# A change to a kernel

A Trainium2 kernel in raw Bass. Each change is traced through the code before it is run; then its result is given, and at the end why.

## The inputs

From the reference program:

~~~python
kernel_name = 'mk_seq_preln_d4_jaxref_r8_82fd76'
~~~

The reference program's inputs, by name, type and shape:

~~~text
L0_attn_x: float32 [2, 1024, 256]
L0_attn_Wq: float32 [256, 256]
L0_attn_bq: float32 [256]
L0_attn_Wk: float32 [256, 256]
L0_attn_bk: float32 [256]
L0_attn_Wv: float32 [256, 256]
L0_attn_bv: float32 [256]
L0_attn_Wo: float32 [256, 256]
L0_attn_bo: float32 [256]
L0_ffn_in_gamma: float32 [256]
L0_ffn_in_beta: float32 [256]
L0_ffn_agg_w: float32 [256, 256]
L0_ffn_agg_b: float32 [256]
L0_ffn_pn_gamma: float32 [256]
L0_ffn_pn_beta: float32 [256]
L0_ffn_d1_w: float32 [256, 1024]
L0_ffn_d1_b: float32 [1024]
L0_ffn_d2_w: float32 [1024, 256]
L0_ffn_d2_b: float32 [256]
L0_ffn_bc_w: float32 [256, 256]
L0_ffn_bc_b: float32 [256]
L0_ffn_gate_w: float32 [256, 256]
L0_ffn_gate_b: float32 [256]
L0_ffn_out_gamma: float32 [256]
L0_ffn_out_beta: float32 [256]
L1_attn_Wq: bfloat16 [4, 256, 256]
L1_attn_bq: bfloat16 [4, 256]
L1_attn_Wk: bfloat16 [4, 256, 256]
L1_attn_bk: bfloat16 [4, 256]
L1_attn_Wv: bfloat16 [4, 256, 256]
L1_attn_bv: bfloat16 [4, 256]
L1_attn_Wo: bfloat16 [4, 256, 256]
L1_attn_bo: bfloat16 [4, 256]
L1_ffn_w_norm: float32 [256]
L1_ffn_w_router: float32 [256, 32]
L1_ffn_w_gate: float32 [32, 256, 176]
L1_ffn_w_up: float32 [32, 256, 176]
L1_ffn_w_down: float32 [32, 176, 256]
L1_ffn_sw_gate: float32 [256, 704]
L1_ffn_sw_up: float32 [256, 704]
L1_ffn_sw_down: float32 [704, 256]
L1_ffn_w_shared_gate: float32 [256, 1]
L2_attn_ln_w: float32 [256]
L2_attn_ln_b: float32 [256]
L2_attn_in_proj_w: float32 [1288, 256]
L2_attn_dt_bias: float32 [8]
L2_attn_A_log: float32 [8]
L2_attn_Dp: float32 [8]
L2_attn_norm_w: float32 [512]
L2_attn_out_proj_w: float32 [256, 512]
L2_attn_fc1_w: float32 [1024, 256]
L2_attn_fc1_b: float32 [1024]
L2_attn_fc2_w: float32 [256, 1024]
L2_attn_fc2_b: float32 [256]
L2_ffn_gate_w: float32 [8, 256]
L2_ffn_expert_gate: float32 [8, 176, 256]
L2_ffn_expert_up: float32 [8, 176, 256]
L2_ffn_expert_down: float32 [8, 256, 176]
L2_ffn_shared_gate: float32 [352, 256]
L2_ffn_shared_up: float32 [352, 256]
L2_ffn_shared_down: float32 [256, 352]
L3_attn_w_qkvz: float32 [8192, 256]
L3_attn_w_ba: float32 [64, 256]
L3_attn_conv_w: float32 [6144, 1, 4]
L3_attn_A_log: float32 [32]
L3_attn_dt_bias: float32 [32]
L3_attn_norm_weight: float32 [64]
L3_attn_w_out: float32 [256, 2048]
L3_ffn_w_gate_up: float32 [2048, 256]
L3_ffn_w_proj: float32 [256, 1024]
~~~

## The kernel

This version passes the check below. Parts that the changes do not touch are left out, as marked.

~~~python
import numpy as np
from contextlib import ExitStack
import concourse.bass as bass
from concourse import mybir
FIRST_STAGE, LAST_STAGE = 0, 7
F32 = mybir.dt.float32
BF16 = mybir.dt.bfloat16
I32 = mybir.dt.int32
U32 = mybir.dt.uint32
ALU = mybir.AluOpType
ACT = mybir.ActivationFunctionType
AX = mybir.AxisListType
P = 128
B, S, H = 2, 1024, 256
T = B * S
NT = T // P
KC = H // P
# ... lines 18 to 21 left out
        sb = lambda name, shape, dt=F32: es.enter_context(nc.sbuf_tensor(name, shape, dt))
# ... lines 23 to 34 left out
        self.core, self.nc, self.tag, self.es, self.sems = core, core.nc, tag, ExitStack(), []
# ... lines 36 to 44 left out
    def sb(self, name, shape, dt=F32):
        return self.es.enter_context(self.nc.sbuf_tensor(f"{self.tag}_{name}", shape, dt))
    def sem(self, name):
        self.sems.append(self.nc.alloc_semaphore(f"{self.tag}_{name}"))
        return self.sems[-1]
# ... lines 50 to 57 left out
        block = ph.block()
        piece = lambda i: range(i * NT // PIECES, (i + 1) * NT // PIECES)
        @block.sync
        def _(sp):
            for i in range(PIECES):
                t0, t1 = piece(i).start, piece(i).stop
                sp.dma_start(core.x[:, t0:t1, :], core.dram["x"][:, t0:t1, :]).then_inc(loaded[i], 16)
        @block.vector
        def _(dve):
            for i in range(PIECES):
                dve.wait_ge(loaded[i], 16)
                for t in piece(i):
                    measure(core, dve, t)
        @block.gpsimd
        def _(pool):
            pool.memset(core.ident[:], 0.0).then_inc(filled, 1)
            pool.memset(core.ones[:], 1.0)
            for i, v in enumerate((1e-5, 1e-6, float(np.finfo(np.float32).eps), 1.0)):
                pool.memset(core.eps[:, i:i + 1], v)
            pool.wait_ge(filled, 1)
            pool.affine_select(out=core.ident[:], in_=core.ident[:], compare_op=ALU.not_equal, fill=1.0,
                               base=0, pattern=[[-1, P]], channel_multiplier=1).then_inc(shaped, 1)
            pool.wait_ge(shaped, 1)
# ... lines 81 to 87 left out
        h_ready, turned, copied = ph.sem("h"), ph.sem("turned"), ph.sem("copied")
        block = ph.block()
        @block.vector
        def _(dve):
            for t in range(NT):
                dve.bn_aggr(mv[:, t, :], core.stats[:, t, :]).then_inc(mv_ready, 1)
            dve.wait_ge(std_ready, 1)
            dve.reciprocal(rstd[:], std[:]).then_inc(rstd_ready, 1)
            dve.wait_ge(rstd_ready, 1)
            for t in range(NT):
                dve.tensor_scalar(core.h[:, t, :], core.x[:, t, :], mv[:, t, 0:1], rstd[:, t:t + 1],
                                  ALU.subtract, ALU.mult).then_inc(h_ready, 1)
        @block.scalar
        def _(act):
            act.wait_ge(mv_ready, NT)
            act.activation(std[:], mv[:, :, 1], ACT.Sqrt, bias=core.eps[:, 0:1]).then_inc(std_ready, 1)
            for u in range(NT // 2):
                act.wait_ge(turned, u + 1)
                act.activation(core.hT[:, :, u * 2 * P:(u + 1) * 2 * P],
                               core.ps[:, u % 4, :].rearrange("p (k n) -> p k n", k=KC), ACT.Copy).then_inc(copied, 1)
        @block.tensor
        def _(pe):
            for u in range(NT // 2):
                if u >= 4:
                    pe.wait_ge(copied, u - 3)
                pe.wait_ge(h_ready, 2 * u + 2)
                for k in range(KC):
                    for j in range(2):
                        c = k * 2 * P + j * P
                        last = pe.transpose(core.ps[:, u % 4, c:c + P], core.h[:, 2 * u + j, k * P:(k + 1) * P],
                                            core.ident[:])
                last.then_inc(turned, 1)
# ... lines 120 to 124 left out
def attention0(core):
    nc, ps, hT, dram = core.nc, core.ps, core.hT, core.dram
    with Phase(core, "a0") as ph:
        wqk = ph.sb("wqk", [P, HF0, KC, 4, P])
        wv, bv = ph.sb("wv", [P, KC, H]), ph.sb("bv", [P, H])
# ... lines 130 to 152 left out
        block = ph.block()
# ... lines 154 to 196 left out
        def _(sp):
            sp.dma_start(wqk[:, 0], dram["a0_wqk"][:, 0]).then_inc(wload0, 16)
            for dst, name in ((bqk, "a0_bqk"), (cos, "a0_cos"), (sin, "a0_sin"), (par, "a0_par")):
                sp.dma_start(dst[:], dram[name]).then_inc(const, 16)
            sp.dma_start(wqk[:, 1], dram["a0_wqk"][:, 1]).then_inc(wload1, 16)
            sp.dma_start(wv[:], dram["a0_wv"]).then_inc(wvload, 16)
            for dst, name in ((bv, "a0_bv"), (gather, "a0_gather"), (spread, "a0_spread"), (pick, "a0_pick"), (wo, "a0_wo")):
                sp.dma_start(dst[:], dram[name]).then_inc(const2, 16)
        @block.gpsimd
        def _(pool):
# ... lines 207 to 215 left out
            pool.affine_select(out=causalT[:], in_=causalT[:], compare_op=ALU.is_ge, fill=-1.0e30, base=0,
                               pattern=[[1, P]], channel_multiplier=-1).then_inc(idb, 1)
# ... lines 218 to 408 left out
        def _(dve):
# ... lines 410 to 464 left out
            def turned(u):
# ... lines 466 to 540 left out
    def __init__(self, eng, sem, base=0):
        self.eng, self.sem, self.base, self.n = eng, sem, base, 0
# ... lines 543 to 549 left out
def thought0(core):
    nc, ps, hT, dram = core.nc, core.ps, core.hT, core.dram
    with Phase(core, "f0") as ph:
# ... lines 553 to 570 left out
        block = ph.block()
        HALF = NT // B
# ... lines 573 to 576 left out
        over = lambda v: v.unsqueeze(1).broadcast_to([P, KC, B])
        @block.sync
        def _(sp):
            for dst, name in ((cols, "f0_cols"), (agg, "f0_agg"), (gate_w, "f0_gate_w")):
                sp.dma_start(dst[:], dram[name]).then_inc(load_first, 16)
            for dst, name in ((d1, "f0_d1"), (d2, "f0_d2"), (bc, "f0_bc"), (bc_b, "f0_bc_b"), (gate_b, "f0_row_gate_b"), (out_g, "f0_row_g"), (out_b, "f0_row_b")):
                src = dram[name]
                if name.startswith("f0_row"):
                    src = src.broadcast_to([P, H])
                sp.dma_start(dst[:], src).then_inc(load, 16)
# ... lines 587 to 744 left out
        def _(pool):
            pool.wait_ge(load, 16 * 7)
            for n in range(NT):
                pool.tensor_tensor(core.x[:, n, :], core.x[:, n, :], out_b[:], ALU.add)
            for n in range(NT):
                pool.wait_ge(gated, n + 1)
                pool.tensor_tensor(gate[:, n, :], gate[:, n, :], gate_b[:], ALU.add).then_inc(biased, 1)
            pool.wait_ge(bc_ready, 1)
            own = Chain(pool, pool_own)
            for b in range(B):
                for n in range(b * HALF, b * HALF + ON_POOL):
                    pool.wait_ge(sig, n // 4 + 1)
                    own.link(pool.tensor_tensor(o[:, n, :], gate[:, n, :], bcast[:, b, :], ALU.mult))
                    pool.tensor_tensor(o[:, n, :], o[:, n, :], core.h[:, n, :], ALU.add).then_inc(o_ready, 1)
# ... lines 759 to 774 left out
def attention1(core):
    nc, ps, hT, dram = core.nc, core.ps, core.hT, core.dram
    with Phase(core, "a1") as ph:
# ... lines 778 to 792 left out
        block = ph.block()
# ... lines 794 to 798 left out
        def _(sp):
            sp.dma_start(b16[:, 0:LAYERS1], dram["a1_b"]).then_inc(load0, 16)
            sp.dma_start(w16[:, 0], dram["a1_w"][:, 0]).then_inc(load0, 16)
            sp.dma_start(w16[:, 1:LAYERS1], dram["a1_w"][:, 1:]).then_inc(load, 16)
            ternary.transfers(sp)
# ... lines 804 to 935 left out
        def _(dve):
# ... lines 937 to 944 left out
            def layer(l, s):
# ... lines 946 to 960 left out
                for n in range(NT):
                    top, neg, row = nmax[:, n % 2:n % 2 + 1], nbias[:, n % 2:n % 2 + 1], rowc[:, n:n + 1]
# ... lines 963 to 1001 left out
SC = len(SM)
EG = 4
DROPPED = float(1 << 20)
def experts1(core):
    nc = core.nc
    with Phase(core, "m1") as outer:
        wv = outer.sb("wv", [P, TOP1, NT])
        gidx = outer.sb("gidx", [P, TOP1, NT], I32)
        rows_in = nc.dram_tensor("m1_rows_in", [E1 * CAP1, H], F32).ap()
        rows_out = nc.dram_tensor("m1_rows_out", [E1 * CAP1, H], F32).ap()
        sgu, sd = outer.sb("sgu", [P, KC, 2, FS1]), outer.sb("sd", [P, SC, H])
        sgate = outer.sb("sgate", [P, NT])
        wgu, wd = outer.sb("wgu", [P, 2, EG, KC, 2 * F1]), outer.sb("wd", [FH1, 2, EG, 2, H])
# ... lines 1015 to 1045 left out
def route1(core, rows_in, wv, gidx, sgu, sd, sgate, wgu, wd):
    nc, ps, hT, dram, x1 = core.nc, core.ps, core.hT, core.dram, core.h
    with Phase(core, "r1") as ph:
        wn, wr = ph.sb("wn", [P, H]), ph.sb("wr", [P, KC, E1 + 1])
        before, base = ph.sb("before", [P, P]), ph.sb("base", [P, E1])
        four_t, zero = ph.sb("four_t", [P, NT]), ph.sb("zero", [P, 2048])
# ... lines 1052 to 1063 left out
        silu, hid = ph.sb("silu", [P, 3, BANK]), ph.sb("hid", [P, 2, SC, BANK])
# ... lines 1065 to 1069 left out
        block = ph.block()
        NTB = T // BANK
        HALF = NT // 2
# ... lines 1073 to 1075 left out
        def _(sp):
            sp.dma_start(wn[:], dram["m1_wn"].broadcast_to([P, H])).then_inc(load, 16)
            for dst, name in ((wr, "m1_wr"), (sgu, "m1_sgu"), (sd, "m1_sd")):
                sp.dma_start(dst[:], dram[name]).then_inc(load, 16)
            sp.wait_ge(zeroed, 1)
            for i in range(4):
                sp.dma_start(rows_in.rearrange("(p r) n -> p (r n)", p=P)[:, i * 2048:(i + 1) * 2048],
                             zero[:]).then_inc(zero_put, 16)
            for g in range(2):
                sp.dma_start(wgu[:, g], dram["m1_wgu"][g].rearrange("p e k n -> p (e k n)")).then_inc(groups, 16)
                sp.dma_start(wd[:, g], dram["m1_wd"][g].rearrange("p e k n -> p (e k n)")).then_inc(groups, 16)
            sp.wait_ge(groups, 16 * 4)
        @block.gpsimd
        def _(pool):
# ... lines 1090 to 1092 left out
            pool.iota(base[:], pattern=[[CAP1, E1]], base=0, channel_multiplier=0,
                      allow_small_or_imprecise_dtypes=True).then_inc(consts, 1)
            pool.iota(four_t[:], pattern=[[TOP1, NT]], base=0, channel_multiplier=0,
                      allow_small_or_imprecise_dtypes=True).then_inc(consts, 1)
            pool.wait_ge(consts, 4)
            pool.affine_select(out=before[:], in_=before[:], compare_op=ALU.is_gt, fill=0.0, base=0,
                               pattern=[[1, P]], channel_multiplier=-1).then_inc(consts, 1)
# ... lines 1100 to 1103 left out
            for r in range(TOP1):
                pool.wait_ge(routed, r + 1)
                for t in range(NT):
                    pool.indirect_dma_start(out=rows_in, out_offset=bass.IndirectOffsetOnAxis(ap=sidx[:, r, t:t + 1], axis=0),
                                            in_=x1[:, t, :], in_offset=None, bounds_check=E1 * CAP1 - 1,
                                            oob_is_err=False).then_inc(scattered, 16)
# ... lines 1110 to 1227 left out
def expert_rows1(core, rows_in, rows_out, wgu, wd):
    nc, ps, dram = core.nc, core.ps, core.dram
    with Phase(core, "e1") as ph:
        xe, xeT = ph.sb("xe", [P, 2, EG, H]), ph.sb("xeT", [P, EG, KC, P])
        silu, hid = ph.sb("silu", [FH1, EG, 2, P]), ph.sb("hid", [FH1, EG, 2, P])
# ... lines 1233 to 1235 left out
        turned, xT_ready, gu, silu_ready, hid_ready, down, y_ready = (
            ph.sem(n) for n in ("turned", "xT", "gu", "silu", "hid", "down", "y"))
        block = ph.block()
        NG = E1 // EG
        xin = rows_in.rearrange("(g e p) n -> g p e n", e=EG, p=P)
        yout = rows_out.rearrange("(g e p) n -> g p e n", e=EG, p=P)
        @block.sync
        def _(sp):
            def one(ap, g, dims):
                return ap[bass.ds(g, 1)].rearrange(f"o p {dims} -> (o p) {dims}")
            for s in range(2):
                sp.dma_start(xe[:, s], one(xin, s, "e n")).then_inc(loaded[s], 16)
            with sp.Fori(1, NG // 2) as i:
                for s in range(2):
                    g = 2 * i + s
                    sp.wait_ge(down, g - 1)
                    sp.dma_start(wgu[:, s], one(dram["m1_wgu"], g, "e k n")).then_inc(loaded[s], 16)
                    sp.dma_start(wd[:, s], one(dram["m1_wd"], g, "e k n")).then_inc(loaded[s], 16)
                    sp.dma_start(xe[:, s], one(xin, g, "e n")).then_inc(loaded[s], 16)
# ... lines 1255 to 1303 left out
        def _(dve):
            with dve.Fori(0, NG // 2) as i:
                for s in range(2):
                    n = 2 * i + s
                    for b in range(2):
                        dve.wait_ge(turned, 2 * n + b + 1)
                        dve.tensor_copy(xeT[:, 2 * b:2 * b + 2].rearrange("p e k n -> p (e k n)"), ps[:, b, :]).then_inc(xT_ready, 1)
                    for e in range(EG):
                        dve.wait_ge(silu_ready, EG * n + e + 1)
                        dve.tensor_tensor(hid[:, e, :, :], ps[0:FH1, 2 + e, 2 * P:4 * P].rearrange("p (q n) -> p q n", q=2),
                                          silu[:, e, :, :], ALU.mult).then_inc(hid_ready, 1)
def combine1(core, rows_out, wv, gidx, sgu, sd, sgate):
    nc, ps = core.nc, core.ps
    RING = 8
    with Phase(core, "c1") as ph:
        row = ph.sb("row", [P, RING, H])
        silu, hid = ph.sb("silu", [P, 3, BANK]), ph.sb("hid", [P, 2, SC, BANK])
        fetched = [ph.sem(f"fetched{i}") for i in range(RING)]
        added, gu, silu_ready, hid_ready, down, x_added = (ph.sem(n) for n in ("added", "gu", "silu", "hid", "down", "x_added"))
        block = ph.block()
# ... lines 1324 to 1326 left out
        def _(pool):
            for n in range(NT * TOP1):
                t, r = n // TOP1, n % TOP1
                if n >= RING:
                    pool.wait_ge(added, n - RING + 1)
                pool.indirect_dma_start(out=row[:, n % RING, :], out_offset=None, in_=rows_out,
                                        in_offset=bass.IndirectOffsetOnAxis(ap=gidx[:, r, t:t + 1], axis=0),
                                        bounds_check=E1 * CAP1 - 1, oob_is_err=False).then_inc(fetched[n % RING], 16)
        @block.tensor
        def _(pe):
            shared_rows(pe, core, blocks, sgu, sd, hid, gu, hid_ready, down, x_added)
        @block.scalar
        def _(act):
            shared_silu(act, core, silu, gu, hid_ready, silu_ready)
        @block.vector
        def _(dve):
            def add_rows(t):
                for r in range(TOP1):
                    n = t * TOP1 + r
                    dve.wait_ge(fetched[n % RING], 16 * (n // RING + 1))
# ... lines 1347 to 1354 left out
            for b, tb in enumerate(blocks):
# ... lines 1356 to 1361 left out
                for j in range(4):
                    t = 4 * tb + j
                    dve.wait_ge(down, 2 * b + j // 2 + 1)
# ... lines 1365 to 1371 left out
def layout_experts1(a):
    g = lambda n: a["L1_ffn_" + n]
    gate, up = (g(n).reshape(E1 // EG, EG, KC, P, F1).transpose(0, 3, 1, 2, 4) for n in ("w_gate", "w_up"))
    sd = np.zeros((P, SC, H), np.float32)
# ... lines 1376 to 1391 left out
def affine_norm2(core):
    nc, ps, dram, h = core.nc, core.ps, core.dram, core.h
    with Phase(core, "n2") as ph:
# ... lines 1395 to 1397 left out
        load, stat, aggr, std_ready, own_dve, x_h, h_ready, turned, copied = (
            ph.sem(n) for n in ("load", "stat", "aggr", "std", "own_dve", "x_h", "h", "turned", "copied"))
        block = ph.block()
        @block.sync
        def _(sp):
            sp.dma_start(w[:], dram["s2_ln_w"]).then_inc(load, 16)
            sp.dma_start(b[:], dram["s2_ln_b"]).then_inc(load, 16)
        @block.gpsimd
        def _(pool):
            for t in range(NT):
                pool.tensor_tensor(core.x[:, t, :], core.x[:, t, :], h[:, t, :], ALU.add).then_inc(x_h, 1)
        @block.vector
        def _(dve):
            own = Chain(dve, own_dve)
            for t in range(NT):
                dve.bn_stats(stats[:, t, :], h[:, t, :]).then_inc(stat, 1)
            for t in range(NT):
                dve.wait_ge(stat, t + 1)
                dve.bn_aggr(mv[:, t, :], stats[:, t, :]).then_inc(aggr, 1)
            dve.wait_ge(std_ready, 1)
            own.link(dve.reciprocal(rstd[:], std[:]))
            for t in range(NT):
                dve.wait_ge(x_h, t + 1)
                dve.tensor_scalar(h[:, t, :], h[:, t, :], mv[:, t, 0:1], rstd[:, t:t + 1], ALU.subtract,
                                  ALU.mult).then_inc(h_ready, 1)
        @block.scalar
        def _(act):
            act.wait_ge(aggr, NT)
            act.activation(std[:], mv[:, :, 1], ACT.Sqrt, bias=core.eps[:, 0:1]).then_inc(std_ready, 1)
            act.wait_ge(load, 32)
            for u in range(NT // 2):
                act.wait_ge(turned, u + 1)
                for k in range(KC):
                    last = act.activation(core.hT[:, k, u * 2 * P:(u + 1) * 2 * P], ps[:, u % 4, k * 2 * P:(k + 1) * 2 * P], ACT.Identity,
                                          bias=b[:, k:k + 1], scale=w[:, k:k + 1])
                last.then_inc(copied, 1)
        @block.tensor
        def _(pe):
            for u in range(NT // 2):
                if u >= 4:
                    pe.wait_ge(copied, u - 3)
                pe.wait_ge(h_ready, 2 * u + 2)
                for k in range(KC):
                    for j in range(2):
                        c = k * 2 * P + j * P
                        last = pe.transpose(ps[:, u % 4, c:c + P], h[:, 2 * u + j, k * P:(k + 1) * P], core.ident[:])
                last.then_inc(turned, 1)
def scan_mlp2(core):
    nc, ps, hT, dram = core.nc, core.ps, core.hT, core.dram
    with Phase(core, "c2") as ph:
# ... lines 1448 to 1456 left out
        upto, after = ph.sb("upto", [P, P]), ph.sb("after", [P, P])
# ... lines 1458 to 1467 left out
        hid = core.h[:].rearrange("p t n -> p (t n)").rearrange("p (a m n) -> p a m n", a=2, m=MC2)
        (load_tok, load, load_mlp, const, tokp, tok_r, dt_e, dt_r, dA_r, bcp, bc_r, gp, g_r, own_dve, seg_in, segp,
         dec_e, cbp, m_r, x_r, xp_r, intra, interp, upd, inter_r, st_r, y_r, y2_r, ss_r, sd_r, na_r,
         ring_p, evicted, out_p, x_added, biased, op_r) = (ph.sem(n) for n in (
# ... lines 1472 to 1474 left out
        block = ph.block()
        SEG, CB, RING, INTRA, INTER, UPD, OUT = 0, 1, (2, 3), 4, 5, 6, 7
        order = [b * NQ + c for c in range(NQ) for b in range(B)]
# ... lines 1478 to 1494 left out
        def _(sp):
            sp.dma_start(wtok[:], dram["s2_wtok"]).then_inc(load_tok, 16)
            sp.dma_start(dtb[:], dram["s2_dtb"].broadcast_to([P, NH2])).then_inc(load_tok, 16)
            for dst, name in ((wbc, "s2_wbc"), (wz, "s2_wz")):
                sp.dma_start(dst[:], dram[name]).then_inc(load, 16)
            for dst, name, n in ((na, "s2_alog", NH2), (dp, "s2_dp", NH2)):
                sp.dma_start(dst[:], dram[name].broadcast_to([P, n])).then_inc(load, 16)
            sp.dma_start(b2[:], dram["s2_b2"].broadcast_to([P, H])).then_inc(load_mlp, 16)
            for dst, name in ((f1, "s2_f1"), (b1, "s2_b1"), (op, "s2_op"), (nw, "s2_nw"), (f2, "s2_f2")):
                sp.dma_start(dst[:], dram[name]).then_inc(load_mlp, 16)
        @block.gpsimd
        def _(pool):
# ... lines 1507 to 1513 left out
            pool.affine_select(out=upto[:], in_=upto[:], compare_op=ALU.is_ge, fill=0.0, base=0,
                               pattern=[[1, P]], channel_multiplier=-1).then_inc(const, 1)
            pool.affine_select(out=after[:], in_=after[:], compare_op=ALU.is_gt, fill=0.0, base=0,
                               pattern=[[-1, P]], channel_multiplier=1).then_inc(const, 1)
            pool.affine_select(out=notyet[:], in_=notyet[:], compare_op=ALU.is_ge, fill=-1.0e30, base=0,
                               pattern=[[0, 4], [1, P]], channel_multiplier=-1).then_inc(const, 1)
# ... lines 1520 to 1527 left out
            for n, t in enumerate(order):
                s = n % 2
                if n >= 2:
                    pool.wait_ge(y_r, n - 1)
# ... lines 1532 to 1541 left out
        def _(pe):
# ... lines 1543 to 1620 left out
            def within(n):
                s = n % 2
                pe.wait_ge(m_r, 2 * n + 2)
                if n >= 1:
                    pe.wait_ge(y_r, n)
# ... lines 1626 to 1690 left out
        def _(act):
# ... lines 1692 to 1724 left out
            def turn_copy(n):
# ... lines 1726 to 1728 left out
                act.activation(yT[:, n % 3, :], ps[:, bank("turn", n), :], ACT.Copy).then_inc(evicted, 1)
# ... lines 1730 to 1737 left out
            for t in range(NT):
                act.wait_ge(tokp, t + 1)
                act.activation(tok[:, t, :], ps[:, t % 4, 0:2 * P], ACT.Copy).then_inc(tok_r, 1)
# ... lines 1741 to 1776 left out
        def _(dve):
# ... lines 1778 to 1837 left out
            for i in range(NT + 2):
# ... lines 1839 to 1858 left out
                if i < NT:
# ... lines 1860 to 1866 left out
                    dve.tensor_tensor(y[:, s, :], ps[:, INTRA, :], inter[:, s, :], ALU.add).then_inc(y_r, 1)
                    dve.wait_ge(y_r, n + 1)
# ... lines 1869 to 1877 left out
def layout_mixer2(a):
# ... lines 1879 to 1881 left out
    tokw = np.concatenate([x, bm, dt]).T
    c = cm.reshape(KV2, J2, N2, H).transpose(1, 0, 2, 3).reshape(J2, P, H)
    wbc = np.concatenate([bm[None], c]).transpose(2, 0, 1)
    return {"s2_ln_w": as_cols(g("ln_w")), "s2_ln_b": as_cols(g("ln_b")), "s2_wtok": k_major(tokw), "s2_wz": k_major(z.T),
            "s2_wbc": wbc.reshape(KC, P, 1 + J2, P).transpose(1, 0, 2, 3), "s2_dtb": g("dt_bias")[None], "s2_alog": g("A_log")[None],
            "s2_dp": g("Dp")[None], "s2_nw": as_cols(g("norm_w")), "s2_op": k_major(g("out_proj_w").T),
            "s2_f1": k_major(g("fc1_w").T), "s2_b1": as_cols(g("fc1_b")), "s2_f2": k_major(g("fc2_w").T),
            "s2_b2": g("fc2_b")[None]}
E2, I2, SH2 = 8, 176, 352
TOP2 = 2
SM2 = [min(P, SH2 - c) for c in range(0, SH2, P)]
SC2 = len(SM2)
# ... lines 1894 to 1912 stand in the diff
        pe.wait_ge(hid_r, n - 2)
    for s in range(2):
        for k in range(KC):
            last = pe.matmul(core.ps[0:m, 2 * (n % 3) + s, :], sgu[:, k, s, c * P:c * P + m], core.hT[:, k, tb * BANK:(tb + 1) * BANK],
                             start=(k == 0), stop=(k == KC - 1))
    last.then_inc(gu, 1)
def shared_down2(pe, core, b, sd, hid, hid_r, down, x_added):
    pe.wait_ge(hid_r, (b + 1) * SC2)
    for j in range(4):
        if b >= 1 and j % 2 == 0:
            pe.wait_ge(x_added, 4 * b + j - 2)
        for c in range(SC2):
            last = pe.matmul(core.ps[:, 6 + j // 2, (j % 2) * H:(j % 2 + 1) * H], hid[0:SM2[c], b, c, j * P:(j + 1) * P], sd[0:SM2[c], c, :],
                             start=(c == 0), stop=(c == SC2 - 1))
        if j % 2:
            last.then_inc(down, 1)
def shared_silu2(act, core, silu, gu, hid_r, silu_r):
    for n in range(2 * SC2):
        m = SM2[n % SC2]
        act.wait_ge(gu, n + 1)
# ... lines 1933 to 1942 stand in the diff
        pad = 2 * E2
        lmax, lsum, linv = ph.sb("lmax", [P, NT]), ph.sb("lsum", [P, NT]), ph.sb("linv", [P, NT])
        ex, prob, left = ph.sb("ex", [P, NT, E2]), ph.sb("prob", [P, NT, pad]), ph.sb("left", [P, NT, pad])
        top = ph.sb("top", [P, NT, 8])
        mask, cnt, pos = ph.sb("mask", [P, NT, E2]), ph.sb("cnt", [P, NT, E2]), ph.sb("pos", [P, NT, E2])
        offs, prod, got = ph.sb("offs", [P, NT + 1, E2]), ph.sb("prod", [P, NT, E2]), ph.sb("got", [P, TOP2, NT])
        over, passed = ph.sb("over", [P, E2, NT]), ph.sb("passed", [P, TILES2, E2])
# ... lines 1950 to 1958 stand in the diff
        LOG, CNT = 7, 6
        @block.sync
        def _(sp):
            sp.dma_start(wr[:], dram["e2_wr"]).then_inc(load_r, 16)
# ... lines 1963 to 1969 stand in the diff
                sp.dma_start(wd[:, e], dram["e2_ed"][e]).then_inc(experts, 16)
            sp.wait_ge(experts, 16 * 2 * E2)
        @block.gpsimd
        def _(pool):
            pool.memset(zero[:], 0.0).then_inc(zeroed, 1)
            pool.memset(before[:], 1.0).then_inc(consts, 1)
            pool.memset(prob[:], 2.0).then_inc(consts, 1)
            pool.iota(two_t[:], pattern=[[TOP2, NT]], base=0, channel_multiplier=0,
                      allow_small_or_imprecise_dtypes=True).then_inc(consts, 1)
            pool.iota(steps[:], pattern=[[P, NT]], base=0, channel_multiplier=0,
                      allow_small_or_imprecise_dtypes=True).then_inc(consts, 1)
            pool.iota(tiles[:], pattern=[[1, TILES2]], base=0, channel_multiplier=0,
                      allow_small_or_imprecise_dtypes=True).then_inc(consts, 1)
# ... lines 1983 to 1994 stand in the diff
        def _(pe):
            pe.wait_ge(load_r, 16)
            for t in range(NT):
                for k in range(KC):
                    last = pe.matmul(ps[:, LOG, t * E2:(t + 1) * E2], hT[:, k, t * P:(t + 1) * P], wr[:, k, :], start=(k == 0),
                                     stop=(k == KC - 1))
            last.then_inc(logit, 1)
            pe.wait_ge(load, 16 * 2)
            for c in range(SC2 - 1):
                shared_up2(pe, core, 0, c, 0, sgu, gu, hid_r)
            pe.wait_ge(mask_r, 1)
            pe.wait_ge(consts, 6)
            flat = mask[:].rearrange("p t e -> p (t e)")
            pe.matmul(ps[:, CNT, 0:NT * E2], before[:], flat, start=True, stop=True)
            pe.matmul(ps[:, CNT, NT * E2:2 * NT * E2], core.ones[:], flat, start=True, stop=True).then_inc(counted, 1)
            shared_up2(pe, core, 0, SC2 - 1, 0, sgu, gu, hid_r)
            pe.wait_ge(routed, 1)
            shared_down2(pe, core, 0, sd, hid, hid_r, down, x_added)
            for c in range(SC2):
                shared_up2(pe, core, 1, c, 1, sgu, gu, hid_r)
# ... lines 2015 to 2020 stand in the diff
        @block.vector
        def _(dve):
            own = Chain(dve, own_dve)
            dve.wait_ge(logit, 1)
            dve.wait_ge(consts, 6)
            lg = ps[:, LOG, 0:NT * E2].rearrange("p (t e) -> p t e", e=E2)
# ... lines 2027 to 2035 left out
            own.link(dve.memset(top[:, :, TOP2:8], 2.0))
# ... lines 2037 to 2062 left out
            for r in range(TOP2):
                chosen(got[:, r, :], r, pos[:])
                dve.tensor_copy(idx[:, r, :], got[:, r, :]).then_inc(routed, 1)
            own.link(dve.tensor_tensor(passed[:], ends[:].unsqueeze(1).broadcast_to([P, TILES2, E2]),
                                       tiles[:].unsqueeze(2).broadcast_to([P, TILES2, E2]), ALU.is_le))
            own.link(dve.tensor_reduce(owner[:], passed[:], AX.X, ALU.add))
            own.link(dve.tensor_scalar(owner[:], owner[:], float(E2 - 1), None, ALU.min))
            dve.tensor_copy(eid[:], owner[:])
# ... lines 2071 to 2075 left out
            for r in range(TOP2):
                chosen(wv[:, r, :], r, ex[:])
            for b in range(2):
                for c in range(SC2):
                    n, m = b * SC2 + c, SM2[c]
                    dve.wait_ge(silu_r, n + 1)
                    dve.tensor_tensor(hid[0:m, b, c, :], ps[0:m, 2 * (n % 3) + 1, :], silu[0:m, n % 3, :], ALU.mult).then_inc(hid_r, 1)
                for j in range(4):
                    t = 4 * b + j
                    dve.wait_ge(down, 2 * b + j // 2 + 1)
                    dve.tensor_tensor(core.x[:, t, :], ps[:, 6 + j // 2, (j % 2) * H:(j % 2 + 1) * H], core.x[:, t, :],
                                      ALU.add).then_inc(x_added, 1)
def expert_rows2(core, rows_in, rows_out, eid, wgu, wd):
# ... lines 2089 to 2111 stand in the diff
            def turn_in(i):
                s = i % WR
                pe.wait_ge(loaded[s], 16 * (i // WR + 1))
                if i >= 2:
                    pe.wait_ge(xT_r, i - 1)
                for k in range(KC):
                    last = pe.transpose(ps[:, XT + i % 2, k * P:(k + 1) * P], x[:, s, k * P:(k + 1) * P], core.ident[:])
                last.then_inc(turned, 1)
            def gate_up(i):
                e = pe.value_load(eid[0:1, i:i + 1], min_val=0, max_val=E2 - 1)
                pe.wait_ge(xT_r, i + 1)
                if i >= 2:
                    pe.wait_ge(hid_r, i - 1)
                for k in range(KC):
                    last = pe.matmul(ps[:, GU + i % 2, 0:2 * I2], xT[:, i % 2, k, :], wgu[:, bass.ds(e, 1), k, :].rearrange("p o n -> p (o n)"), start=(k == 0), stop=(k == KC - 1))
                last.then_inc(gu, 1)
            def turn_hid(i):
                pe.wait_ge(hid_r, i + 1)
                if i >= 2:
                    pe.wait_ge(hT_r, i - 1)
                for c, m in enumerate(IM2):
                    last = pe.transpose(ps[0:m, HT + i % 2, c * P:(c + 1) * P], hid[:, i % 2, c * P:c * P + m], core.ident[:])
                last.then_inc(hturned, 1)
            def project_down(i):
                e = pe.value_load(eid[0:1, i:i + 1], min_val=0, max_val=E2 - 1)
                pe.wait_ge(hT_r, i + 1)
                if i >= 2:
                    pe.wait_ge(y_r, i - 1)
                for c, m in enumerate(IM2):
                    last = pe.matmul(ps[:, Y + i % 2, 0:H], hidT[0:m, i % 2, c, :], wd[0:m, bass.ds(e, 1), c, :].rearrange("p o n -> p (o n)"), start=(c == 0), stop=(c == IC2E - 1))
                last.then_inc(down, 1)
            turn_in(0)
            for i in range(TILES2 + 2):
                if i + 1 < TILES2:
                    turn_in(i + 1)
                if i < TILES2:
                    gate_up(i)
                if 0 <= i - 1 < TILES2:
                    turn_hid(i - 1)
                if 0 <= i - 2 < TILES2:
                    project_down(i - 2)
        @block.scalar
        def _(act):
            for i in range(TILES2 + 2):
                if i < TILES2:
                    act.wait_ge(gu, i + 1)
                    if i >= 2:
                        act.wait_ge(hid_r, i - 1)
                    act.activation(silu[:, i % 2, :], ps[:, GU + i % 2, 0:I2], ACT.Silu).then_inc(silu_r, 1)
                if i >= 2:
                    n = i - 2
                    act.wait_ge(down, n + 1)
# ... lines 2164 to 2173 stand in the diff
                dve.wait_ge(turned, i + 1)
# ... lines 2175 to 2180 stand in the diff
                    copy_in(i + 1)
                if i < TILES2:
                    dve.wait_ge(silu_r, i + 1)
                    if i >= 2:
                        dve.wait_ge(hturned, i - 1)
                    dve.tensor_tensor(hid[:, i % 2, :], ps[:, GU + i % 2, I2:2 * I2], silu[:, i % 2, :], ALU.mult).then_inc(hid_r, 1)
                if i >= 1:
                    n = i - 1
                    dve.wait_ge(hturned, n + 1)
                    if n >= 2:
                        dve.wait_ge(down, n - 1)
# ... lines 2192 to 2214 stand in the diff
                for c in range(SC2):
                    shared_up2(pe, core, b, c, tb, sgu, gu, hid_r)
                shared_down2(pe, core, b, sd, hid, hid_r, down, x_added)
        @block.scalar
        def _(act):
            shared_silu2(act, core, silu, gu, hid_r, silu_r)
# ... lines 2221 to 2233 stand in the diff
            def inner(b, c):
                n, m = b * SC2 + c, SM2[c]
                dve.wait_ge(silu_r, n + 1)
                dve.tensor_tensor(hid[0:m, b, c, :], ps[0:m, 2 * (n % 3) + 1, :], silu[0:m, n % 3, :], ALU.mult).then_inc(hid_r, 1)
            def add_shared(b, pair):
                for j in (2 * pair, 2 * pair + 1):
                    t = 4 * blocks[b] + j
                    dve.wait_ge(down, 2 * b + pair + 1)
# ... lines 2242 to 2265 left out
            dve.wait_ge(added, TOP2 * NT)
            measure(core, dve, NT - 1)
def layout_experts2(a):
    g = lambda n: a["L2_ffn_" + n]
    sd, ed = np.zeros((P, SC2, H), np.float32), np.zeros((E2, P, IC2E, H), np.float32)
# ... lines 2271 to 2281 left out
HALF = CH3
# ... lines 2283 to 2301 left out
def gates3(core, ct, beta, gl, eg, egr, gcs):
    nc, ps, hT, dram = core.nc, core.ps, core.hT, core.dram
    with Phase(core, "b3") as ph:
        wba, dtb, na = ph.sb("wba", [P, KC, 4 * PAIRS3]), ph.sb("dtb", [4 * PAIRS3, 1]), ph.sb("na", [P, PAIRS3])
        z = ph.sb("z", [4 * PAIRS3, T])
        load, zp, zd, bap, beta_r, va_r, own, mag_r, ln_r, na_r, gl_r, sums, e_r = (
            ph.sem(n) for n in ("load", "zp", "zd", "bap", "beta", "va", "own", "mag", "ln", "na", "gl", "sums", "e"))
        block = ph.block()
# ... lines 2310 to 2319 left out
        def _(sp):
            sp.dma_start(ct[:], dram["d3_const"]).then_inc(load, 16)
            sp.dma_start(wba[:], dram["d3_wba"]).then_inc(load, 16)
            sp.dma_start(dtb[:], dram["d3_dtb"]).then_inc(load, 16)
            for h in range(2):
                sp.dma_start(na[64 * h:64 * h + 64], dram["d3_alog"][h:h + 1].broadcast_to([64, PAIRS3])).then_inc(load, 16)
# ... lines 2326 to 2351 left out
        def _(act):
# ... lines 2353 to 2369 left out
            act.activation(flat(eg), flat(eg), ACT.Copy, scale=-1.0).then_inc(e_r, 1)
# ... lines 2371 to 2392 left out
def heads3(core, ct, beta, gl, eg, egr, gcs):
    nc, ps, hT, dram = core.nc, core.ps, core.hT, core.dram
    with Phase(core, "h3") as ph:
# ... lines 2396 to 2405 left out
        gm, dec, xT, mT, wc, u_, pT, st = (compact(n) for n in ("gm", "dec", "xT", "mT", "wc", "u", "pT", "st"))
# ... lines 2407 to 2424 left out
        (load, wkload, wqload, wvload, wzload, woload, const, proj, ev, pz, zv, cv_d, gm_d, trk, trv, ksq_d, own, sse_d,
         sqv_r, bep_d, k_ev, v_ev, seg, dec_d, db_d, eg_p, egx, qe_d, qsq_d, kk, nt_d, at_d,
         nc_d, nc3_d, xt_d, nq_d, nd_d, sub, xm_d, xd_d, nx, y_d, y4_d, xy, x_d, tt, xtx, uw_p, w_d, u_d, wk, mt_d, pt_d,
         s_p, s_d, loc, o_p, o_d, sqo_d, sqa, ms_p, lnd, rs_d, rz, on_d, y_p, xa) = (ph.sem(n) for n in names)
        block = ph.block()
# ... lines 2430 to 2448 left out
        turned = lambda n: ps[:, n:n + 2, :].rearrange("p a (j n) -> p a j n", n=HALF)
        wide = lambda n: ps[:, n:n + 2, :].rearrange("p a (j w n) -> p a j w n", w=2, n=HALF)
# ... lines 2451 to 2505 left out
        def _(pool):
# ... lines 2507 to 2523 left out
            def solve(f):
# ... lines 2525 to 2530 left out
                for k in range(DB3 - 1):
                    below, left = DB3 - 1 - k, k + 1
                    column = grid(nd)[:, k + 1:DB3, k:k + 1].broadcast_to([P, below, left])
                    row = xb[:, k * DB3:k * DB3 + left].unsqueeze(1).broadcast_to([P, below, left])
# ... lines 2535 to 2539 left out
            def spread(f, p):
                pool.wait_ge(gm_d, 2 * p[0] + 2) if p else pool.wait_ge(xm_d, 2 * f[0] + 2)
                pool.wait_ge(x_d, 2 * f[0] + 2)
                for r in (1, 3):
                    pool.tensor_tensor(xT[quarter(r), :, side(r)], xx[quarter(r), 1, :, :], one(r), ALU.mult).then_inc(xt_d, 1)
# ... lines 2545 to 2564 left out
            def start(f, p):
                pool.tensor_copy(identb[:], core.ident[:]).then_inc(const, 1)
                pool.tensor_copy(notyet[:], ct[:, NOTYET].unsqueeze(1).broadcast_to([P, GC3, HALF])).then_inc(const, 1)
                pool.memset(xT[:], 0.0).then_inc(const, 1)
# ... lines 2569 to 2598 left out
        def _(pe):
            pe.wait_ge(const, 3)
            def hold(sem, value):
                pe.wait_ge(sem, value)
# ... lines 2603 to 3274 left out
        self.core = core
# ... lines 3276 to 3281 left out
        core.t3_q = core.nc.dram_tensor("t3_q", [P, W3], BF16).ap()
# ... lines 3283 to 3316 left out
def ternary3(core):
# ... lines 3318 to 3321 left out
    with Phase(core, "t3") as ph:
        wgu = ph.sb("wgu", [P, KC, 2 * HID3], BF16)
# ... lines 3324 to 3327 left out
        silu, hid, sq = ph.sb("silu", [P, 3, BANK]), ph.sb("hid", [P, MC3, BANK]), ph.sb("sq", [P, 2, MC3, BANK])
# ... lines 3329 to 3332 left out
        idb, turned, copied, split, stored = (ph.sem(n) for n in ("idb", "turned", "copied", "split", "stored"))
        gu, silu_r, hid_r, sq_r, added, ssum, std_r, rinv_r, out_p, x_added, high_r, rest_r, mid_r, low_r = (
            ph.sem(n) for n in ("gu", "silu", "hid", "sq", "added", "ssum", "std", "rinv", "out", "x", "high", "rest", "mid", "low"))
        block = ph.block()
# ... lines 3337 to 3342 left out
        def _(sp):
            for i, load in enumerate(loads):
                piece = slice(i * W3 // PIECES, (i + 1) * W3 // PIECES)
                sp.dma_start(hi[:, piece], core.t3_q[:, piece]).then_inc(load, 16)
            for t in range(0, NT, 2):
                sp.wait_ge(x_added, t + 2)
                sp.dma_start(core.dram["out"][:, t:t + 2, :], core.x[:, t:t + 2, :]).then_inc(stored, 16)
            sp.wait_ge(stored, 16 * NT // 2)
# ... lines 3351 to 3498 left out
        core = Core(nc, es, dram)
# ... lines 3500 to 3523 left out
~~~

## The check

Each version is built for the chip and then run in the instruction-level simulator with its race detector on. The run must end, and the outputs must be finite and agree with the reference within bounds. A version can fail by a data race, a semaphore race, a deadlock, NaN or inf, wrong values, a read of memory that it has not written, or a refusal by the build. The simulator fills memory that was never written with NaN and refuses most reads of bytes that still belong to an earlier tile.

## Change 1, to the kernel above

~~~diff
--- before.py
+++ after.py
@@ -1894,19 +1894,19 @@
 IM2 = [min(P, I2 - c) for c in range(0, I2, P)]
 IC2E = len(IM2)
 TILES2 = TOP2 * NT + E2 - 1
+RW2 = H + 1
 def experts2(core):
     nc = core.nc
     with Phase(core, "e2") as outer:
         wv = outer.sb("wv", [P, TOP2, NT])
-        idx = outer.sb("idx", [P, TOP2, NT], I32)
         eid = outer.sb("eid", [P, TILES2], I32)
-        rows_in = nc.dram_tensor("e2_rows_in", [TILES2 * P, H], F32).ap()
-        rows_out = nc.dram_tensor("e2_rows_out", [TILES2 * P, H], F32).ap()
+        rows_in = nc.dram_tensor("e2_rows_in", [TILES2 * P, RW2], F32).ap()
+        rows_out = nc.dram_tensor("e2_rows_out", [P + TOP2 * T, H], F32).ap()
         sgu, sd = outer.sb("sgu", [P, KC, 2, SH2]), outer.sb("sd", [P, SC2, H])
         wgu, wd = outer.sb("wgu", [P, E2, KC, 2 * I2]), outer.sb("wd", [P, E2, IC2E, H])
-        route2(core, rows_in, wv, idx, eid, sgu, sd, wgu, wd)
+        route2(core, rows_in, wv, eid, sgu, sd, wgu, wd)
         expert_rows2(core, rows_in, rows_out, eid, wgu, wd)
-        combine2(core, rows_out, wv, idx, sgu, sd)
+        combine2(core, rows_out, wv, sgu, sd)
 def shared_up2(pe, core, b, c, tb, sgu, gu, hid_r):
     n, m = b * SC2 + c, SM2[c]
     if n >= 3:
@@ -1933,10 +1933,13 @@
         if n >= 3:
             act.wait_ge(hid_r, n - 2)
         act.activation(silu[0:m, n % 3, :], core.ps[0:m, 2 * (n % 3), :], ACT.Silu).then_inc(silu_r, 1)
-def route2(core, rows_in, wv, idx, eid, sgu, sd, wgu, wd):
+def route2(core, rows_in, wv, eid, sgu, sd, wgu, wd):
     nc, ps, hT, dram = core.nc, core.ps, core.hT, core.dram
-    ZW = TILES2 * H // 4
+    ZN = 3
+    ZW = TILES2 * RW2 // ZN
     with Phase(core, "r2") as ph:
+        idx = ph.sb("idx", [P, TOP2, NT], I32)
+        wide = ph.sb("wide", [P, TOP2, NT, RW2])
         wr = ph.sb("wr", [P, KC, E2])
         before, zero = ph.sb("before", [P, P]), ph.sb("zero", [P, ZW])
         two_t, steps, tiles = ph.sb("two_t", [P, NT]), ph.sb("steps", [P, NT]), ph.sb("tiles", [P, TILES2])
@@ -1950,9 +1953,9 @@
         need, ends, base, owner = ph.sb("need", [P, E2]), ph.sb("ends", [P, E2]), ph.sb("base", [P, E2]), ph.sb("owner", [P, TILES2])
         silu, hid = ph.sb("silu", [P, 3, BANK]), ph.sb("hid", [P, 2, SC2, BANK])
         (load_r, load, zeroed, zero_put, consts, logit, ex_in, ex_r, own_dve, mask_r, counted, routed, scattered, gu, silu_r, hid_r,
-         down, x_added, experts) = (ph.sem(n) for n in (
+         down, x_added, experts, widened) = (ph.sem(n) for n in (
              "load_r", "load", "zeroed", "zero_put", "consts", "logit", "ex_in", "ex", "own_dve", "mask", "counted", "routed",
-             "scattered", "gu", "silu", "hid", "down", "x", "experts"))
+             "scattered", "gu", "silu", "hid", "down", "x", "experts", "widened"))
         block = ph.block()
         NTB = T // BANK
         each = lambda v: v.unsqueeze(2).broadcast_to([P, NT, E2])
@@ -1963,7 +1966,7 @@
             for dst, name in ((sgu, "e2_sgu"), (sd, "e2_sd")):
                 sp.dma_start(dst[:], dram[name]).then_inc(load, 16)
             sp.wait_ge(zeroed, 1)
-            for i in range(4):
+            for i in range(ZN):
                 sp.dma_start(rows_in.rearrange("(p r) n -> p (r n)", p=P)[:, i * ZW:(i + 1) * ZW], zero[:]).then_inc(zero_put, 16)
             for e in range(E2):
                 sp.dma_start(wgu[:, e], dram["e2_egu"][e]).then_inc(experts, 16)
@@ -1983,12 +1986,17 @@
             pool.wait_ge(consts, 5)
             pool.affine_select(out=before[:], in_=before[:], compare_op=ALU.is_gt, fill=0.0, base=0,
                                pattern=[[1, P]], channel_multiplier=-1).then_inc(consts, 1)
-            pool.wait_ge(zero_put, 16 * 4)
+            for r in range(TOP2):
+                pool.iota(wide[:, r, :, H], pattern=[[P, NT]], base=P + r * T, channel_multiplier=1,
+                          allow_small_or_imprecise_dtypes=True).then_inc(consts, 1)
+            pool.wait_ge(zero_put, 16 * ZN)
+            pool.wait_ge(widened, TOP2)
+            pool.wait_ge(consts, 6 + TOP2)
             for r in range(TOP2):
                 pool.wait_ge(routed, r + 1)
                 for t in range(NT):
                     pool.indirect_dma_start(out=rows_in, out_offset=bass.IndirectOffsetOnAxis(ap=idx[:, r, t:t + 1], axis=0),
-                                            in_=core.h[:, t, :], in_offset=None, bounds_check=TILES2 * P - 1,
+                                            in_=wide[:, r, t, :], in_offset=None, bounds_check=TILES2 * P - 1,
                                             oob_is_err=False).then_inc(scattered, 16)
             pool.wait_ge(scattered, 16 * NT * TOP2)
         @block.tensor
@@ -2015,6 +2023,8 @@
             shared_down2(pe, core, 1, sd, hid, hid_r, down, x_added)
         @block.scalar
         def _(act):
+            for r in range(TOP2):
+                act.activation(wide[:, r, :, 0:H], core.h[:], ACT.Copy).then_inc(widened, 1)
             act.wait_ge(ex_in, 1)
             act.activation(ex[:], ex[:], ACT.Exp).then_inc(ex_r, 1)
             shared_silu2(act, core, silu, gu, hid_r, silu_r)
@@ -2089,23 +2099,34 @@
     nc, ps, dram = core.nc, core.ps, core.dram
     WR = 8
     with Phase(core, "g2") as ph:
-        x, xT = ph.sb("x", [P, WR, H]), ph.sb("xT", [P, 2, KC, P])
+        x, xT = ph.sb("x", [P, WR, RW2]), ph.sb("xT", [P, 2, KC, P])
+        dest = ph.sb("dest", [P, TILES2], I32)
         silu, hid, hidT = ph.sb("silu", [P, 2, I2]), ph.sb("hid", [P, 2, I2]), ph.sb("hidT", [P, 2, IC2E, P])
         y = ph.sb("y", [P, WR, H])
         loaded = [ph.sem(f"loaded{i}") for i in range(WR)]
         stored = [ph.sem(f"stored{i}") for i in range(WR)]
-        turned, xT_r, gu, silu_r, hid_r, hturned, hT_r, down, y_r = (
-            ph.sem(n) for n in ("turned", "xT", "gu", "silu", "hid", "hturned", "hidT", "down", "y"))
+        turned, xT_r, gu, silu_r, hid_r, hturned, hT_r, down, y_r, dest_r = (
+            ph.sem(n) for n in ("turned", "xT", "gu", "silu", "hid", "hturned", "hidT", "down", "y", "dest"))
         block = ph.block()
         XT, GU, HT, Y = 0, 2, 4, 6
         xin = rows_in.rearrange("(g p) n -> g p n", p=P)
-        yout = rows_out.rearrange("(g p) n -> g p n", p=P)
+        @block.gpsimd
+        def _(pool):
+            for n in range(TILES2):
+                pool.wait_ge(dest_r, n + 1)
+                pool.wait_ge(y_r, n + 1)
+                pool.indirect_dma_start(out=rows_out, out_offset=bass.IndirectOffsetOnAxis(ap=dest[:, n:n + 1], axis=0),
+                                        in_=y[:, n % WR, :], in_offset=None, bounds_check=P + TOP2 * T - 1,
+                                        oob_is_err=False).then_inc(stored[n % WR], 16)
+            for s in range(WR):
+                pool.wait_ge(stored[s], 16 * len(range(s, TILES2, WR)))
         @block.sync
         def _(sp):
             for i in range(TILES2):
                 s = i % WR
                 if i >= WR:
                     sp.wait_ge(turned, i - WR + 1)
+                    sp.wait_ge(dest_r, i - WR + 1)
                 sp.dma_start(x[:, s], xin[i]).then_inc(loaded[s], 16)
         @block.tensor
         def _(pe):
@@ -2164,10 +2185,6 @@
                     if n >= WR:
                         act.wait_ge(stored[n % WR], 16 * (n // WR))
                     act.activation(y[:, n % WR, :], ps[:, Y + n % 2, 0:H], ACT.Copy).then_inc(y_r, 1)
-                    act.wait_ge(y_r, n + 1)
-                    act.dma_start(yout[n], y[:, n % WR]).then_inc(stored[n % WR], 16)
-            for s in range(WR):
-                act.wait_ge(stored[s], 16 * len(range(s, TILES2, WR)))
         @block.vector
         def _(dve):
             def copy_in(i):
@@ -2175,6 +2192,7 @@
                 if i >= 2:
                     dve.wait_ge(gu, i - 1)
                 dve.tensor_copy(xT[:, i % 2].rearrange("p k n -> p (k n)"), ps[:, XT + i % 2, 0:KC * P]).then_inc(xT_r, 1)
+                dve.tensor_copy(dest[:, i:i + 1], x[:, i % WR, H:H + 1]).then_inc(dest_r, 1)
             copy_in(0)
             for i in range(TILES2 + 1):
                 if i + 1 < TILES2:
@@ -2192,23 +2210,23 @@
                     for c, m in enumerate(IM2):
                         last = dve.tensor_copy(hidT[0:m, n % 2, c, :], ps[0:m, HT + n % 2, c * P:(c + 1) * P])
                     last.then_inc(hT_r, 1)
-def combine2(core, rows_out, wv, idx, sgu, sd):
+def combine2(core, rows_out, wv, sgu, sd):
     nc, ps = core.nc, core.ps
     with Phase(core, "c2m") as ph:
-        row = ph.sb("row", [P, TOP2 * NT, H])
+        row = ph.sb("row", [P, TOP2, NT, H])
         silu, hid = ph.sb("silu", [P, 3, BANK]), ph.sb("hid", [P, 2, SC2, BANK])
-        fetched = [ph.sem(f"fetched{i}") for i in range(NT)]
+        GT = 4
+        fetched = [ph.sem(f"fetched{i}") for i in range(NT // GT)]
         added, gu, silu_r, hid_r, down, x_added = (ph.sem(n) for n in ("added", "gu", "silu", "hid", "down", "x"))
         block = ph.block()
         NTB = T // BANK
         blocks = range(NTB // 2, NTB)
-        @block.gpsimd
-        def _(pool):
-            for t in range(NT):
+        yin = rows_out[P:P + TOP2 * T, :].rearrange("(r t p) n -> r p t n", r=TOP2, p=P)
+        @block.sync
+        def _(sp):
+            for g in range(NT // GT):
                 for r in range(TOP2):
-                    pool.indirect_dma_start(out=row[:, TOP2 * t + r, :], out_offset=None, in_=rows_out,
-                                            in_offset=bass.IndirectOffsetOnAxis(ap=idx[:, r, t:t + 1], axis=0),
-                                            bounds_check=TILES2 * P - 1, oob_is_err=False).then_inc(fetched[t], 16)
+                    sp.dma_start(row[:, r, g * GT:(g + 1) * GT, :], yin[r][:, g * GT:(g + 1) * GT, :]).then_inc(fetched[g], 16)
         @block.tensor
         def _(pe):
             for b, tb in enumerate(blocks):
@@ -2221,13 +2239,13 @@
         @block.vector
         def _(dve):
             def add_rows(t):
-                dve.wait_ge(fetched[t], 16 * TOP2)
+                dve.wait_ge(fetched[t // GT], 16 * TOP2)
                 for r in range(TOP2):
                     if TOP2 * t + r >= 1:
                         dve.wait_ge(added, TOP2 * t + r)
                     if r == 0 and t >= NT // 2:
                         dve.wait_ge(x_added, t - NT // 2 + 1)
-                    dve.scalar_tensor_tensor(out=core.x[:, t, :], in0=row[:, TOP2 * t + r, :], scalar=wv[:, r, t:t + 1],
+                    dve.scalar_tensor_tensor(out=core.x[:, t, :], in0=row[:, r, t, :], scalar=wv[:, r, t:t + 1],
                                              in1=core.x[:, t, :], op0=ALU.mult, op1=ALU.add).then_inc(added, 1)
                     if r == 0 and t >= 1:
                         measure(core, dve, t - 1)
~~~

### Trace

1. The hunks, in order.
- `experts2`: `RW2 = 257`; `rows_in` becomes [TILES2·128, 257], `rows_out` [128 + 2·T, 256]; `idx` leaves the outer phase.
- `route2` head: `ZN = 3`, `ZW = TILES2 * RW2 // ZN`; new SBUF `idx` and `wide` [128, 2, 16, 257].
- New semaphore `widened`.
- SP: three zero DMAs instead of four.
- Pool: two iotas into `wide[:, r, :, H]` raising `consts`; waits on `zero_put`, `widened`, `consts`; the scatter reads `wide`.
- ACT: two copies of `core.h` into `wide[:, r, :, 0:H]`.
- `expert_rows2`: `x` is 257 wide; new `dest` (I32) and `dest_r`; a Pool block scatters `y` by `dest`; SP also waits on `dest_r`.
- ACT: the store, its `y_r` wait and the final `stored` waits are removed.
- DVE `copy_in`: a copy of `x[:, i % WR, H:H + 1]` into `dest`.
- `combine2`: `row` is [128, 2, 16, 256]; four `fetched` semaphores; plain SP loads replace the gathers.
- `add_rows`: waits on `fetched[t // GT]`, reads `row[:, r, t, :]`.

2. Constants and zero fill. NT = 16, T = 2048, TILES2 = 2·16 + 8 − 1 = 39, so `rows_in` has 4992 rows. The view `(p r) n -> p (r n)` gives 39·257 = 10023 elements per partition. ZW = 3341 and 3·3341 = 10023, so slices 0:3341, 3341:6682 and 6682:10023 cover everything, column 256 included. `zero_put` ends at 48, the value of `pool.wait_ge(zero_put, 16 * ZN)`.

3. Does `r2` fit in SBUF? Bytes per partition:
- Core: `x`, `h`, `hT` 16384 each, `ident` and `ones` 512 each: 50176, plus `stats` and `eps`, whose shapes are left out.
- Outer: `wv` 128, `eid` 156, `sgu` 5632, `sd` 3072, `wgu` 22528, `wd` 16384: 47900.
- Phase: `wide` 32896, `zero` 13364, `silu` 6144, `hid` 12288, `idx` 128, `before` 512, `prob` and `left` 2048, `passed` 1248, the other printed tiles about 5050: about 73700.

The sum is about 172000 bytes. The Trainium skill, SBUF — State Buffer, gives about 208 KiB usable, leaving some 40 KB. The Core allocation lines are left out. `g2` grows by under 200 bytes and `row` keeps 32768.

4. Can the new increments of `consts` meet an old wait? The increments are `before` memset 1, `prob` memset 2, three iotas 3 to 5, `affine_select` 6, new iotas 7 and 8. PE and DVE hold `wait_ge(consts, 6)`. All eight come from Pool instructions, the first five fenced by `pool.wait_ge(consts, 5)`. The Trainium skill, GPSIMD Engine Reference, says each Q7 core runs a strict FIFO and an instruction completes once all eight cores are done. It warns that consecutive instructions are no barrier for data one core reads from another's partitions. The iotas read nothing. Each core finishes its share of `affine_select` before its share of the iota, so 6 still marks the `affine_select`. `pool.wait_ge(consts, 6 + TOP2)` asks for 8, the final count.

5. Writers and readers of `wide`. ACT writes columns 0:256 and Pool column 256: different bytes. ACT reads `core.h` at the head of its block with no wait; the previous phase wrote it, no printed line of `route2` writes it, and the phase fence in `Phase` is left out. The operand has two free dims, [16, 256] with step 257, fp32, SBUF to SBUF. The scatter follows `widened` ≥ 2, `consts` ≥ 8, `zero_put` ≥ 48 and `routed` ≥ r + 1. Its rows are 257 wide on both sides. The iota value is 128 + r·2048 + t·128 + p: 128 at the first, 2175 at r=0, t=15, p=127, and 4223 at the last. All are exact in fp32, and 4223 equals `bounds_check=P + TOP2 * T - 1`. `idx` is no longer passed out of `route2`.

6. The `dest` copy. It reads `x` slot i % 8 on DVE, which never waits on `loaded`. The chain: `pe.wait_ge(loaded[s], 16 * (i // WR + 1))`, the transposes raise `turned`, and `copy_in` begins with `dve.wait_ge(turned, i + 1)`. So the load has landed. Overwrite: at i=8 SP waits for `turned` ≥ 1 and `dest_r` ≥ 1 before refilling slot 0; at i=38 for 31, the readers of tile 30 in slot 6. `copy_in` runs for 0 to 38, so `dest_r` ends at 39. Each copy writes its own column of `dest`.

7. Waits that left with the ACT store. `act.wait_ge(y_r, n + 1)` reappears on Pool, and so do the final `stored` waits: slot 0 has tiles 0, 8, 16, 24, 32, so 80; slot 7 has four, so 64. `act.wait_ge(stored[n % WR], 16 * (n // WR))` stays: at n=8, `stored[0]` ≥ 16 needs only `dest_r` ≥ 1 and `y_r` ≥ 1. No cycle forms, and each `stored` semaphore has one DMA in flight.

8. Are the destinations of the scatter unique? Routing writes 2·2048 = 4096 of the 4992 rows of `rows_in`. At least 896 rows keep the zero fill, so their column 256 is 0.0 and their `dest` is 0. Row 0 passes the bounds check, so `oob_is_err=False` drops nothing. A tile has 128 rows, so those 896 rows lie in at least 7 tiles, whatever the routing. At least seven DMAs therefore write `rows_out[0]`, most from several partitions. The Trainium skill, DMA: Bandwidth & Descriptors, requires unique indices within one scatter and states that only a wait on the completion semaphore orders two DMAs.

9. What orders those DMAs? Scatter n waits on `dest_r` and `y_r` only. `y_r` ≥ n + 1 implies ACT passed `stored[n % 8]` ≥ 16·(n // 8) and its earlier waits, which cover scatters up to n − 8. Scatters n − 7 to n − 1 can be in flight. All seven or more padded tiles would need to lie eight apart, yet 39 tiles hold at most five such (0, 8, 16, 24, 32). Two padded tiles are thus within seven of each other, and their writes to row 0 are unordered. The removed `yout[n]` store gave each tile its own rows. `yin` starts at row 128, so row 0 is never read and the values are unharmed.

10. `combine2`. `yin[r][p, t]` is row 128 + r·2048 + t·128 + p, the iota value. Each token and rank was scattered once, so rows 128 to 4223 are written and the unwritten rows 1 to 127 are not read. `fetched[g]` takes two DMAs and `16 * TOP2` = 32 is the full count; t=5 waits on `fetched[1]`, which loads tiles 4:8.

11. Weighing. Space, counts, indices and waits close. The remaining fault is the write-after-write on DRAM row 0 of `rows_out` between scatters that no semaphore orders, present for any routing and met in `expert_rows2`. If the detector does not follow indexed DRAM rows, the run would pass, since nothing reads that row. The forecast is a data race.

Verdict before the run: it fails with a data race (chance of passing: 36 in 100).

### Result

The version failed with a data race.

~~~text
RaceCondition: Single-core race (core 0)
WRITE(e2_rows_out) without proper synchronization with prior op WRITE(e2_rows_out) that updates g2_stored5 to 16, but this WRITE only waited on g2_stored5 >= 0 since its last clear or decrement (200 increments before that are not counted). Both are SDMA packets (numbered per (queue, engine) ring, over the whole run, in the order their producers registered them): prior is packets on SWDGE queue 0 (qPoolDynamic) engines 12,13,14,15 (#165 on engine 0); current is packets on SWDGE queue 0 (qPoolDynamic) engines 4,5,6,7,8,9,10,11,12,13,14,15 (#171 on engine 0): the two DMAs spray these bytes over t [cut]
Prior Instruction I-14705 :  PL DMACopy out=[dt.float32@e2_rows_out_set:[[256, 4224], [1, 256]]] in=[dt.float32@g2_y_set+1280:[[2048, 128], [1, 256]], dt.int32@g2_dest_set+5:[[39, 128], [1, 1]], R[Pool_val_4223_14703]] queue=qPoolDynamic mode=Copy oob_is_err=False cce_op=AluOpType.bypass single_packet=False ant_dge_precooked=False  update:S[g2_stored5]+=16
Current Instruction I-14735 :  PL DMACopy out=[dt.float32@e2_rows_out_set:[[256, 4224], [1, 256]]] in=[dt.float32@g2_y_set+768:[[2048, 128], [1, 256]], dt.int32@g2_dest_set+11:[[39, 128], [1, 1]], R[Pool_val_4223_14733]] queue=qPoolDynamic mode=Copy oob_is_err=False cce_op=AluOpType.bypass single_packet=False ant_dge_precooked=False  update:S[g2_stored3]+=16
~~~

## Trying a fix

Steps 8 and 9 found it. `g2_dest_set+5` and `+11` are tiles 5 and 11, six apart; `g2_stored5` belongs to tile 5, and tile 11, on `g2_stored3`, never waited for 16. The engine text is cut. Padding needs an index that the bounds check drops.

~~~diff
--- before.py
+++ after.py
@@ -1988,5 +1988,5 @@
                                pattern=[[1, P]], channel_multiplier=-1).then_inc(consts, 1)
             for r in range(TOP2):
-                pool.iota(wide[:, r, :, H], pattern=[[P, NT]], base=P + r * T, channel_multiplier=1,
+                pool.iota(wide[:, r, :, H], pattern=[[P, NT]], base=P + r * T - int(DROPPED), channel_multiplier=1,
                           allow_small_or_imprecise_dtypes=True).then_inc(consts, 1)
             pool.wait_ge(zero_put, 16 * ZN)
@@ -2193,5 +2193,5 @@
                     dve.wait_ge(gu, i - 1)
                 dve.tensor_copy(xT[:, i % 2].rearrange("p k n -> p (k n)"), ps[:, XT + i % 2, 0:KC * P]).then_inc(xT_r, 1)
-                dve.tensor_copy(dest[:, i:i + 1], x[:, i % WR, H:H + 1]).then_inc(dest_r, 1)
+                dve.tensor_scalar(dest[:, i:i + 1], x[:, i % WR, H:H + 1], DROPPED, None, ALU.add).then_inc(dest_r, 1)
             copy_in(0)
             for i in range(TILES2 + 1):
~~~

Real rows carry destination minus 1048576, exact in fp32, and the add restores 128 to 4223. Padding becomes 1048576, beyond 4223, so `oob_is_err=False` drops it and every remaining destination is unique, within a scatter too. Counts and space are unchanged. The risks are an iota with a negative base, an I32 output of `tensor_scalar`, and a wholly padded tile whose DMA moves nothing but must still raise `stored`. None seems likely to fail. Chance of passing: 86 in 100.

The patched version passed the check.

The pass confirms that the build takes the negative iota base and the I32 output, and that the run ends with padding at an index beyond the bound. It does not show what a chip does, since the patched version was not run on one. The patch cures the fault: no two scatters share a row, no wait is added, and their overlap stays. Nothing of the change is given up; rows 0 to 127 of `rows_out` are left unused.

## Why change 1 failed

The rule comes from the Trainium skill, DMA: Bandwidth & Descriptors: sharing a queue does not order two DMAs, only a wait on the completion semaphore does. In the kernel before the change `yout[n]` gave each tile its own rows, so stores in flight together had no bytes in common. `yin` starts at row 128, so nothing reads row 0; by the code only the checker objects (chip not run).

The trace in hindsight. Steps 8 and 9 decided it, and both hold: zero-filled rows carry index 0, and `y_r` covers scatters only up to n − 8. Step 4 misplaces one source: that each Q7 core is a strict FIFO stands on the TensorE page, while the GPSIMD page says that a core starts an instruction once it has finished its share of the one before.

The result settles the doubt of step 11. The patched version leaves the scatter waits as they were and passes once the indices differ, so the detector follows indexed rows. The build accepted the space of step 3. Steps 3 and 5 rested on left-out lines (Core allocations, the `Phase` fence) and step 6 on a context line; the patched version leaves those allocations, that fence and that line unchanged.

To carry over. When a plain store becomes an indirect scatter whose index travels with padded rows, compute the index that the padding carries. If it is in bounds and shared, check whether a completion wait orders every pair of scatters that can write that row. Check also whether one scatter holds the index more than once: indices that are in bounds must be unique within one scatter, and no wait can stand between two writes of the same DMA.
